# Key preparation in the prologue: rebuilding the stacked key rows on another engine, with the prologue loads and key items reordered to match

A Trainium2 kernel in raw Bass, reviewed for correctness before it was run.

## The reference

~~~python
import numpy as np
import jax
import jax.numpy as jnp
def _softmax(x, axis=-1):
    return jax.nn.softmax(x, axis=axis)
def _gelu(x):
    return jax.nn.gelu(x, approximate=True)
def _silu(x):
    return jax.nn.silu(x)
def _sigmoid(x):
    return jax.nn.sigmoid(x)
def _layernorm(x, axis=-1, eps=1e-05):
    m = jnp.mean(x, axis=axis, keepdims=True)
    v = jnp.var(x, axis=axis, keepdims=True)
    return (x - m) / jnp.sqrt(v + eps)
def _scatter_add(tgt, idx, src, axis=0):
    return tgt.at[idx].add(src)
def _segment_sum(src, seg, n):
    return jax.ops.segment_sum(src, seg, n)
kernel_name = 'mk_xattn_seq_d1_seqx_r2_e184a8'
def setup_inputs(seed: int=0):
    np.random.seed(seed)
    _w = jnp.asarray
    def _rec_inputs():
        import jax
        import jax.numpy as jnp
        _rk = jax.random.key(seed)
        x = -0.0001108 + 0.9999 * jax.random.normal(jax.random.fold_in(_rk, 1), (2, 2048, 640), jnp.float32)
        _lenS = 2048 - jax.random.randint(jax.random.fold_in(_rk, 7), (2,), 0, max(1, 2048 // 4) + 1, jnp.int32)
        _lenS2 = 154 - jax.random.randint(jax.random.fold_in(_rk, 8), (2,), 0, max(1, 154 // 4) + 1, jnp.int32)
        _ctx_2048P = jax.random.normal(jax.random.fold_in(_rk, 11), (2, 16, 1024), jnp.float32)
        _ctx_2048c = jax.random.dirichlet(jax.random.fold_in(_rk, 511), 0.3 * jnp.ones((16,), jnp.float32), (2, 154))
        _ctx_2048t = jnp.einsum('bsk,bkd->bsd', _ctx_2048c, _ctx_2048P)
        _ctx_2048t = _ctx_2048t * jax.lax.rsqrt(jnp.mean(jnp.square(_ctx_2048t)) + 1e-12) * 0.953939
        ctx_2048 = -0.000395056 + 1.00006 * (_ctx_2048t + 0.3 * jax.random.normal(jax.random.fold_in(_rk, 611), (2, 154, 1024), jnp.float32))
        return (x, ctx_2048)
    x, ctx_2048 = _rec_inputs()
    def _L0_xattn_setup():
        import jax, jax.numpy as jnp
        import numpy as np
        NUM_HEADS = 20
        TEXT_LEN = 77
        IP_SCALE = 1.0
        def _attend(q, k, v, sm_scale):
            scores = jnp.einsum('bhsd,bhld->bhsl', q, k) * sm_scale
            probs = jax.nn.softmax(scores, axis=-1)
            return jnp.einsum('bhsl,bhld->bhsd', probs, v)
        def _split_heads(x, h):
            b, s, c = x.shape
            return x.reshape(b, s, h, c // h).transpose(0, 2, 1, 3)
        def _merge_heads(x):
            b, h, s, d = x.shape
            return x.transpose(0, 2, 1, 3).reshape(b, s, h * d)
        key = jax.random.key(seed)
        ks = jax.random.split(key, 8)
        B, S, C, CC, L = (8, 2048, 640, 1024, TEXT_LEN + 4)
        sd_q = 1.0 / np.sqrt(C)
        sd_kv = 1.0 / np.sqrt(CC)
        return {'hidden_states': jax.random.normal(ks[0], (B, S, C), jnp.float32), 'encoder_hidden_states': jax.random.normal(ks[1], (B, L, CC), jnp.float32), 'Wq': jax.random.normal(ks[2], (C, C), jnp.float32) * sd_q, 'Wk': jax.random.normal(ks[3], (C, CC), jnp.float32) * sd_kv, 'Wv': jax.random.normal(ks[4], (C, CC), jnp.float32) * sd_kv, 'Wk_ip': jax.random.normal(ks[5], (C, CC), jnp.float32) * sd_kv, 'Wv_ip': jax.random.normal(ks[6], (C, CC), jnp.float32) * sd_kv, 'Wo': jax.random.normal(ks[7], (C, C), jnp.float32) * sd_q, 'bo': jnp.zeros((C,), jnp.float32)}
    _L0_xattn_all = _L0_xattn_setup()
    _L0_xattn_in = {k: v for k, v in _L0_xattn_all.items() if k in ('Wq', 'Wk', 'Wv', 'Wk_ip', 'Wv_ip', 'Wo', 'bo')}
    del _L0_xattn_all
    return {'x': x, 'ctx_2048': ctx_2048, 'L0_xattn_Wq': _L0_xattn_in['Wq'], 'L0_xattn_Wk': _L0_xattn_in['Wk'], 'L0_xattn_Wv': _L0_xattn_in['Wv'], 'L0_xattn_Wk_ip': _L0_xattn_in['Wk_ip'], 'L0_xattn_Wv_ip': _L0_xattn_in['Wv_ip'], 'L0_xattn_Wo': _L0_xattn_in['Wo'], 'L0_xattn_bo': _L0_xattn_in['bo']}
def reference(x, ctx_2048, L0_xattn_Wq, L0_xattn_Wk, L0_xattn_Wv, L0_xattn_Wk_ip, L0_xattn_Wv_ip, L0_xattn_Wo, L0_xattn_bo):
    import jax
    import jax.numpy as jnp
    def _L0_xattn_ref(hidden_states, encoder_hidden_states, Wq, Wk, Wv, Wk_ip, Wv_ip, Wo, bo):
        import jax, jax.numpy as jnp
        import numpy as np
        NUM_HEADS = 20
        TEXT_LEN = 77
        IP_SCALE = 1.0
        def _attend(q, k, v, sm_scale):
            scores = jnp.einsum('bhsd,bhld->bhsl', q, k) * sm_scale
            probs = jax.nn.softmax(scores, axis=-1)
            return jnp.einsum('bhsl,bhld->bhsd', probs, v)
        def _split_heads(x, h):
            b, s, c = x.shape
            return x.reshape(b, s, h, c // h).transpose(0, 2, 1, 3)
        def _merge_heads(x):
            b, h, s, d = x.shape
            return x.transpose(0, 2, 1, 3).reshape(b, s, h * d)
        residual = hidden_states
        B, S, C = hidden_states.shape
        H = NUM_HEADS
        D = C // H
        sm_scale = 1.0 / jnp.sqrt(jnp.asarray(D, hidden_states.dtype))
        text = encoder_hidden_states[:, :TEXT_LEN, :]
        ip = encoder_hidden_states[:, TEXT_LEN:, :]
        q = _split_heads(hidden_states @ Wq.T, H)
        k = _split_heads(text @ Wk.T, H)
        v = _split_heads(text @ Wv.T, H)
        out_text = _merge_heads(_attend(q, k, v, sm_scale))
        k_ip = _split_heads(ip @ Wk_ip.T, H)
        v_ip = _split_heads(ip @ Wv_ip.T, H)
        out_ip = _merge_heads(_attend(q, k_ip, v_ip, sm_scale))
        out = out_text + IP_SCALE * out_ip
        out = out @ Wo.T + bo
        return out + residual
    x = _L0_xattn_ref(x, ctx_2048, L0_xattn_Wq, L0_xattn_Wk, L0_xattn_Wv, L0_xattn_Wk_ip, L0_xattn_Wv_ip, L0_xattn_Wo, L0_xattn_bo)
    return x
_drawn_inputs = setup_inputs
def setup_inputs(seed=0):
    import zlib
    import numpy as np
    out = dict(_drawn_inputs(seed))
    spreads = {'L0_xattn_bo': (0.0, 0.1)}
    factors = {}
    for name, (base, spread) in spreads.items():
        noise = np.random.default_rng([zlib.crc32(name.encode()), seed]).standard_normal(out[name].shape)
        drawn = base * np.exp(spread * noise) if base else spread * noise
        out[name] = jnp.asarray(drawn.astype(out[name].dtype))
    for name, factor in factors.items():
        out[name] = (out[name] * factor).astype(out[name].dtype)
    return out
~~~

## The kernel before

This version passed the check below.

Parts that the change does not touch are left out, as marked.

~~~python
from contextlib import ExitStack
import numpy as np
import concourse.bass as bass
from concourse import mybir
ACT = mybir.ActivationFunctionType
ALU = mybir.AluOpType
AXIS = mybir.AxisListType
F32 = mybir.dt.float32
F32R = mybir.dt.float32r
P = 128
BATCHES, SEQ, C, CTX_C = 2, 2048, 640, 1024
HEADS, KEYS, BRANCHES = 20, 77, 2
D = C // HEADS
SCALE = float(np.float32(1.0) / np.sqrt(np.float32(D)))
GROUP = P // D
GROUPS = C // P
CTX_CHUNKS = CTX_C // P
N = 256
SUB = N // P
TILES = BATCHES * SEQ // N
STEPS = TILES // BATCHES
UNITS = TILES * GROUPS
BLK = GROUP * KEYS
SHIFT_ROW = 3 * D
STACK = SHIFT_ROW + BRANCHES
MAXES = SUB * BRANCHES
A_ITEMS = MAXES + 1
SPREAD_LAG = 5
OUT_LAG = 10
HALF = D // 2
WARM_UP = 7
PIECES = [(0, 1), (1, 2), (2, 4), (4, 6), (6, 8)]
DMA = 16
class Unit:
    def __init__(self, t, c):
        carry, c = divmod(c, GROUPS * BATCHES)
        self.t, self.c = t + carry, c
        self.batch, self.g = divmod(c, GROUPS)
        self.slot = c % 2
        self.fixed = isinstance(self.t, int)
# ... lines 41 to 55 left out
def build(nc, x_d, ctx_d, wq_d, wk_d, wv_d, wo_d, bo_d, out_d):
    with ExitStack() as stack:
        def sbuf(name, shape, dt=F32, scope=stack):
            return scope.enter_context(nc.sbuf_tensor(name, shape, dt))
        def psum(name):
            return stack.enter_context(nc.psum_tensor(name, [P, 512], F32))
        def sem(name):
            return stack.enter_context(nc.semaphore(name))
# ... lines 64 to 69 left out
        wo_lo = sbuf("wo_lo", [P, GROUPS, C], F32R)
        k_stack = sbuf("k_stack", [P, BRANCHES, HEADS, BATCHES, KEYS], F32R)
        k_diag = sbuf("k_diag", [P, BRANCHES, GROUPS, BATCHES, GROUP, KEYS], F32R)
        v = sbuf("v", [P, BRANCHES, BATCHES, C])
        bo = sbuf("bo", [P, GROUPS])
# ... lines 75 to 109 left out
        bo_loaded = sem("bo_loaded")
        ctx_loaded = [[sem(f"ctx_loaded{br}_{n}") for n in range(len(PIECES))] for br in range(BRANCHES)]
        wk_loaded = [[sem(f"wk_loaded{br}_{n}") for n in range(len(PIECES))] for br in range(BRANCHES)]
        wv_loaded = [[sem(f"wv_loaded{br}_{n}") for n in range(len(PIECES))] for br in range(BRANCHES)]
        wq_hi_done, wq_lo_done = sem("wq_hi_done"), sem("wq_lo_done")
        wo_hi_done, wo_lo_done = sem("wo_hi_done"), sem("wo_lo_done")
# ... lines 116 to 119 left out
        rows_picked = sem("rows_picked")
        k_acc = sem("k_acc")
        k_hi_done = sem("k_hi_done")
        k_lo_done = sem("k_lo_done")
        k_copied = [sem(f"k_copied{n}") for n in range(2)]
        v_acc = sem("v_acc")
        v_kept = [sem(f"v_kept{n}") for n in range(2)]
# ... lines 127 to 129 left out
        probs_zeroed = sem("probs_zeroed")
        x_hi_done, x_lo_done = sem("x_hi_done"), sem("x_lo_done")
        q_acc = sem("q_acc")
        q_hi_done = sem("q_hi_done")
        q_top_done = sem("q_top_done")
        q_low_done = sem("q_low_done")
        q_third = [sem(f"q_third{s}") for s in range(2)]
        a_ready, a_drained = sem("a_ready"), sem("a_drained")
        max_in = [sem(f"max_in{s}") for s in range(2)]
        b_ready, b_drained = sem("b_ready"), sem("b_drained")
        pv_ready = sem("pv_ready")
        pv_drained = sem("pv_drained")
        inv_done = sem("inv_done")
        sums_kept = sem("sums_kept")
        inv_spread = sem("inv_spread")
        out_ready = sem("out_ready")
        scaled_done = sem("scaled_done")
        y_done = sem("y_done")
        y_added = sem("y_added")
        last_added = sem("last_added")
        attn_done = sem("attn_done")
        attn_hi_done, attn_lo_done = sem("attn_hi_done"), sem("attn_lo_done")
        res_loaded = [sem(f"res_loaded{m}") for m in range(GROUPS)]
        stored = sem("stored")
        INV_STEPS = 3
        K_ITEMS = BRANCHES * GROUPS
        k_banks = [a_ps, b_ps]
        v_banks = [[pv_ps, sum_ps], b_ps]
        turn_banks = [x_ps, pv_ps, sum_ps]
        def group_cols(g):
            return slice(g // 2 * BATCHES * KEYS, (g // 2 + 1) * BATCHES * KEYS)
        LAST = Unit(STEPS - 1, GROUPS)
        last_out = [x_ps, pv_ps, x_ps, pv_ps, x_ps, *a_ps, *b_ps, q_ps]
        LAST_CHUNKS = [LAST.plus(m) for m in range(-GROUPS, GROUPS)]
        def last_place(c):
            return x_raw[:, c.g, :] if c.number() >= LAST.number() else res[:, c.g, :]
        block = stack.enter_context(nc.Block())
        def stages(emit):
            def pair(t):
                for c in range(GROUPS * BATCHES):
                    emit(Unit(t, c))
            pair(0)
            with emit.engine.Fori(1, STEPS - 1) as t:
                pair(t)
            pair(STEPS - 1)
        @block.sync
        def _(sp):
            def pieces(weights, br, loaded, with_ctx=False):
                w = stage[br][:].rearrange("p (k c) -> p k c", k=CTX_CHUNKS)
                for n, (first, end) in enumerate(PIECES):
                    if with_ctx:
                        sp.dma_start(ctx[:, br, first:end], ctx_d[:, br, first:end]).then_inc(ctx_loaded[br][n], DMA)
                    sp.dma_start(w[:, first:end], weights[br, :, first:end]).then_inc(loaded[br][n], DMA)
            pieces(wk_d, 0, wk_loaded, with_ctx=True)
            pieces(wk_d, 1, wk_loaded, with_ctx=True)
            sp.dma_start(wq_raw[:], wq_d).then_inc(wq_loaded, DMA)
            sp.dma_start(x_raw[:], x_d[0, 0]).then_inc(x_loaded, DMA)
            sp.dma_start(bo[:], bo_d).then_inc(bo_loaded, DMA)
            sp.wait_ge(k_acc, 1)
            pieces(wv_d, 0, wv_loaded)
            sp.wait_ge(k_acc, 2)
            pieces(wv_d, 1, wv_loaded)
            sp.dma_start(wo_raw[:], wo_d).then_inc(wo_loaded, DMA)
            sp.wait_ge(x_lo_done, 1)
            sp.dma_start(x_raw[:], x_d[0, 1]).then_inc(x_loaded, DMA)
            def maxima(u):
                wait(sp, a_drained, u.number(A_ITEMS, A_ITEMS))
                for br in range(BRANCHES):
                    sp.dma_start(q_stack[SHIFT_ROW + br:SHIFT_ROW + br + 1, u.slot].bitcast(F32),
                                 max_rows[br * SUB * GROUP:(br + 1) * SUB * GROUP, u.slot, :].bitcast(F32)
                                 ).then_inc(max_in[u.slot], DMA)
            def store(c):
                wait(sp, y_added, c.number(1, 1))
                sp.dma_start(out_d[c.t, c.batch, :, c.g, :], res[:, c.g, :]).then_inc(stored, DMA)
            def load_residual(c):
                wait(sp, stored, c.number(DMA, (1 - GROUPS) * DMA))
                if c.fixed and c.number() == 0:
                    sp.wait_ge(v_acc, BRANCHES)
                sp.dma_start(res[:, c.g, :], x_d[c.t, c.batch, :, c.g, :]).then_inc(res_loaded[c.g], DMA)
            def third_block(u):
                wait(sp, q_top_done, u.number(1, 1))
                sp.dma_start(q_stack[2 * D:3 * D, u.slot].bitcast(F32),
                             q_stack[0:D, u.slot].bitcast(F32)).then_inc(q_third[u.slot], DMA)
            def emit(u):
                ahead = u.tile_plus(2)
                if u.plus(1).exists():
                    maxima(u.plus(1))
                if u.plus(2).exists():
                    third_block(u.plus(2))
                if u.plus(-OUT_LAG).exists():
                    store(u.plus(-OUT_LAG))
                if u.plus(GROUPS - OUT_LAG).exists():
                    load_residual(u.plus(GROUPS - OUT_LAG))
                if u.g == 2 and ahead.exists():
                    wait(sp, x_lo_done, u.tile(1, 2))
                    sp.dma_start(x_raw[:], x_d[ahead.t, ahead.batch]).then_inc(x_loaded, DMA)
            third_block(Unit(0, 0))
            maxima(Unit(0, 0))
            third_block(Unit(0, 1))
            emit.engine = sp
            stages(emit)
            for n, c in enumerate(LAST_CHUNKS):
                sp.wait_ge(last_added, n + 1)
                sp.dma_start(out_d[c.t, c.batch, :, c.g, :], last_place(c)).then_inc(stored, DMA)
            sp.wait_ge(stored, TILES * GROUPS * DMA)
        @block.gpsimd
        def _(pool):
            nc.gpsimd.memset(ident[:], 0.0).then_inc(consts, 1)
            pool.wait_ge(consts, 1)
            nc.gpsimd.affine_select(out=ident[:], in_=ident[:], compare_op=ALU.not_equal, fill=1.0, base=0,
                                    pattern=[[-1, P]], channel_multiplier=1).then_inc(consts, 1)
            nc.gpsimd.memset(sum_one[:], 0.0).then_inc(consts, 1)
            nc.gpsimd.memset(sum_first[:], 1.0).then_inc(consts, 1)
            pool.wait_ge(consts, 4)
            nc.gpsimd.memset(sum_one[:, D - 1:2 * D:HALF], 1.0).then_inc(consts, 1)
            for c in (0, HALF):
                nc.gpsimd.memset(sum_first[:, c + 1:c + BRANCHES * GROUPS], 0.0).then_inc(consts, 1)
            nc.gpsimd.memset(k_diag[:, 1].bitcast(F32), 0.0).then_inc(zeroed, 1)
            nc.gpsimd.memset(spread[:].bitcast(F32), 0.0).then_inc(consts, 1)
            for step, row in enumerate((0, HALF)):
                pool.wait_ge(consts, 8 + step)
                nc.gpsimd.affine_select(out=spread[:], in_=spread[:], compare_op=ALU.not_equal, fill=1.0, base=-row,
                                        pattern=[[-1, BRANCHES * GROUPS], [-D, GROUP], [0, D]],
                                        channel_multiplier=1).then_inc(consts, 1)
            def split_x(u):
                wait(pool, x_hi_done, u.tile(1, 1))
                nc.gpsimd.tensor_tensor(x_lo[:, u.batch], x_raw[:], x_hi[:, u.batch].bitcast(F32),
                                        ALU.subtract).then_inc(x_lo_done, 1)
            def add_branches(u):
                wait(pool, scaled_done, u.number(1, 1))
                s = u.slot
                nc.gpsimd.tensor_tensor(scaled[:, s, 0:N], scaled[:, s, 0:N], scaled[:, s, N:2 * N],
                                        ALU.add).then_inc(attn_done, 1)
            def attn_low(u):
                wait(pool, attn_hi_done, u.number(1, 1))
                nc.gpsimd.tensor_tensor(attn_lo[:, u.batch, u.g, :], scaled[:, u.slot, 0:N], attn_hi[:, u.batch, u.g, :].bitcast(F32),
                                        ALU.subtract).then_inc(attn_lo_done, 1)
            def add_residual(c):
                wait(pool, y_done, c.number(1, 1))
                wait(pool, res_loaded[c.g], c.tile(DMA, DMA))
                nc.gpsimd.tensor_tensor(res[:, c.g, :], y[:, c.slot, :], res[:, c.g, :], ALU.add).then_inc(y_added, 1)
            def emit(u):
                ahead, norm, chunk = u.tile_plus(1), u.plus(-1 - SPREAD_LAG), u.plus(-OUT_LAG)
                if norm.exists():
                    add_branches(norm)
                    attn_low(norm)
                if u.g == 1 and ahead.exists() and not (u.fixed and u.number() == 1):
                    split_x(ahead)
                if chunk.exists():
                    add_residual(chunk)
            split_x(Unit(0, 0))
            split_x(Unit(0, GROUPS))
            emit.engine = pool
            stages(emit)
            add_branches(LAST.plus(-1))
            attn_low(LAST.plus(-1))
            add_branches(LAST)
            for g in range(GROUPS):
                if g + 1 < GROUPS:
                    add_branches(LAST.plus(g + 1))
                attn_low(LAST.plus(g))
        @block.scalar
        def _(act):
            def q_high(u):
                wait(act, q_acc, u.number(1, 1))
                wait(act, a_ready, u.number(A_ITEMS, -A_ITEMS))
                wait(act, q_low_done, u.number(1, -1))
                nc.scalar.activation(q_hi[:, u.slot, :], q_ps[:, 0:N], ACT.Copy).then_inc(q_hi_done, 1)
            def q_top(u, heads):
                wait(act, b_ready, u.number(GROUP, -GROUP))
                wait(act, q_hi_done, u.number(1, 1))
                for j in heads:
                    done = nc.scalar.activation(q_stack[0:D, u.slot, j, :],
                                                q_hi[j * D:(j + 1) * D, u.slot, :].bitcast(F32), ACT.Copy)
                    if j == GROUP - 1:
                        done.then_inc(q_top_done, 1)
            def exp(u, j):
                wait(act, b_ready, u.number(GROUP, j + 1))
                if j == 0:
                    wait(act, pv_ready, u.number())
                nc.scalar.activation(probs[0:KEYS, j, :], b_ps[j % 2][0:KEYS, :], ACT.Exp).then_inc(b_drained, 1)
            def keep_pv(u):
                wait(act, pv_ready, u.number(1, 1))
                wait(act, scaled_done, u.number(1, 1 - SPREAD_LAG))
                nc.scalar.activation(pv_sb[:, u.g, :], pv_ps[:], ACT.Copy).then_inc(pv_drained, 1)
            def split_x(u):
                wait(act, x_loaded, u.tile(DMA, DMA))
                wait(act, q_acc, u.number(1, -GROUPS))
                nc.scalar.activation(x_hi[:, u.batch], x_raw[:], ACT.Copy).then_inc(x_hi_done, 1)
            def keep_sums(u):
                wait(act, pv_ready, u.number(1, GROUPS))
                wait(act, inv_done, u.tile(INV_STEPS))
                nc.scalar.activation(inv[:], sum_ps[:, 0:N], ACT.Copy).then_inc(sums_kept, 1)
            def add_bias(c):
                wait(act, out_ready, c.number(1, 1))
                nc.scalar.activation(y[:, c.slot, :], x_ps[:, 0:N], ACT.Identity, bias=bo[:, c.g:c.g + 1]).then_inc(y_done, 1)
            def attn_high(u):
                wait(act, attn_done, u.number(1, 1))
                nc.scalar.activation(attn_hi[:, u.batch, u.g, :], scaled[:, u.slot, 0:N], ACT.Copy).then_inc(attn_hi_done, 1)
            def emit(u):
                before, ahead, nxt = u.tile_plus(-1), u.tile_plus(2), u.plus(2)
                norm, chunk = u.plus(-1 - SPREAD_LAG), u.plus(-OUT_LAG)
                exp(u, 0)
                exp(u, 1)
                if u.plus(-1).exists():
                    keep_pv(u.plus(-1))
                if u.g == 0 and before.exists():
                    keep_sums(before)
                exp(u, 2)
                if norm.exists():
                    attn_high(norm)
                exp(u, 3)
                if nxt.exists():
                    q_high(nxt)
                    q_top(nxt, range(GROUP))
                if chunk.exists():
                    add_bias(chunk)
                if u.g == GROUPS - 1 and ahead.exists():
                    split_x(ahead)
                if u.fixed and u.number() == 0:
                    split_x(Unit(0, GROUPS))
                if u.fixed and u.number() in range(GROUPS):
                    weight_high(wo_hi[:, u.g], wo_raw[:, u.g], wo_loaded, wo_hi_done)
            def weight_high(hi, raw, loaded, done):
                act.wait_ge(loaded, DMA)
                nc.scalar.activation(hi, raw, ACT.Copy).then_inc(done, 1)
            def keys_high(item):
                br, g = divmod(item, GROUPS)
                act.wait_ge(k_acc, br + 1)
                if g >= 2:
                    act.wait_ge(k_lo_done, item - 1)
                for j in range(GROUP):
                    rows = slice(j * D, (j + 1) * D)
                    done = nc.scalar.activation(
                        k_diag[rows, br, g, :, j, :],
                        k_banks[br][g % 2][rows, group_cols(g)].rearrange("p (b n) -> p b n", b=BATCHES),
                        ACT.Copy, scale=SCALE)
                done.then_inc(k_hi_done, 1)
                act.wait_ge(k_hi_done, item + 1)
                for j in range(GROUP):
                    nc.scalar.activation(k_stack[0:D, br, g * GROUP + j],
                                         k_diag[j * D:(j + 1) * D, br, g, :, j, :].bitcast(F32),
                                         ACT.Copy).then_inc(k_copied[0], 1)
            def keep_v(br):
                act.wait_ge(v_acc, br + 1)
                nc.scalar.activation(v_chan[br][:, 0::2],
                                     v_banks[br][0][:, 0:3 * BATCHES * KEYS].rearrange("p (g n) -> p g n", g=3),
                                     ACT.Copy).then_inc(v_kept[0], 1)
            def place_v(item):
                br, g = divmod(item, GROUPS)
                act.wait_ge(v_turned, item + 1)
                nc.scalar.activation(v[0:KEYS, br, :, g * P:(g + 1) * P],
                                     turn_banks[item % 3][0:KEYS, 0:BATCHES * P].rearrange("p (b c) -> p b c", b=BATCHES),
                                     ACT.Copy).then_inc(v_done[0], 1)
            act.wait_ge(consts, 2)
            act.wait_ge(shift_done, 1)
            for br in range(BRANCHES):
                nc.scalar.activation(k_stack[SHIFT_ROW:STACK, br], k_stack[SHIFT_ROW:STACK, br].bitcast(F32), ACT.Copy,
                                     scale=ident[SHIFT_ROW:STACK, SHIFT_ROW + br:SHIFT_ROW + br + 1]).then_inc(rows_picked, 1)
            act.wait_ge(zeroed, 2)
            for item in range(GROUPS):
                keys_high(item)
            weight_high(wq_hi[:], wq_raw[:], wq_loaded, wq_hi_done)
            split_x(Unit(0, 0))
            for item in range(GROUPS, K_ITEMS):
                keys_high(item)
            keep_v(0)
            q_high(Unit(0, 0))
            q_top(Unit(0, 0), range(GROUP))
            act.wait_ge(v_zeroed, 1)
            for item in range(0, GROUPS, 2):
                place_v(item)
            keep_v(1)
            q_high(Unit(0, 1))
            for item in range(GROUPS + 1, K_ITEMS, 2):
                place_v(item)
            q_top(Unit(0, 1), range(GROUP))
            act.wait_ge(probs_zeroed, 1)
            act.wait_ge(bo_loaded, DMA)
            emit.engine = act
            stages(emit)
            keep_pv(LAST.plus(GROUPS - 1))
            keep_sums(LAST)
            for g in range(-1, GROUPS):
                attn_high(LAST.plus(g))
        @block.vector
        def _(dve):
            nc.vector.memset(k_diag[:, 0].bitcast(F32), 0.0).then_inc(zeroed, 1)
            nc.vector.memset(k_stack[SHIFT_ROW:STACK].bitcast(F32), -1.0).then_inc(shift_done, 1)
            nc.vector.memset(v[64:P], 0.0).then_inc(v_zeroed, 1)
            dve.wait_ge(consts, 2)
            nc.vector.tensor_reduce(low_rows[:], ident[:].rearrange("p (j d) -> p j d", j=GROUP)[:, :, HALF:], AXIS.XY,
                                    ALU.add, negate=True).then_inc(low_rows_done, 1)
            def weight_low(hi, raw, lo, hi_done, count, done):
                dve.wait_ge(hi_done, count)
                nc.vector.tensor_tensor(lo, raw, hi.bitcast(F32), ALU.subtract).then_inc(done, 1)
            def q_low(u):
                wait(dve, q_hi_done, u.number(1, 1))
                wait(dve, b_ready, u.number(GROUP, -GROUP))
                for j in range(GROUP):
                    rows = slice(j * D, (j + 1) * D)
                    done = nc.vector.tensor_tensor(q_stack[D:2 * D, u.slot, j, :], q_ps[rows, 0:N],
                                                   q_hi[rows, u.slot, :].bitcast(F32), ALU.subtract)
                done.then_inc(q_low_done, 1)
            def max_piece(u, k):
                item = u.number(A_ITEMS, k)
                sub, br = divmod(k, BRANCHES)
                wait(dve, a_ready, u.number(A_ITEMS, k + 1))
                bank = a_ps[(u.c * A_ITEMS + k) % 2]
                nc.vector.tensor_reduce(row_max[:, u.slot, br, :, sub],
                                        bank[:, 0:BLK].rearrange("p (j n) -> p j n", j=GROUP), AXIS.X,
                                        ALU.max).then_inc(a_drained, 1)
# ... lines 442 to 446 left out
            def invert_sums(u):
                wait(dve, sums_kept, u.tile(1, 1))
                nc.vector.reciprocal(inv[:], inv[:]).then_inc(inv_done, 1)
                wait(dve, inv_spread, u.number())
                wait(dve, inv_done, u.tile(INV_STEPS, 1))
                nc.vector.tensor_copy(inv_hi[:], inv[:]).then_inc(inv_done, 1)
                wait(dve, inv_done, u.tile(INV_STEPS, 2))
# ... lines 454 to 459 left out
                nc.vector.tensor_tensor(scaled[:, u.slot, :], bank[:], pv_sb[:, u.g, :],
                                        ALU.mult).then_inc(scaled_done, 1)
            def finish_last(n):
                c = LAST_CHUNKS[n]
                dve.wait_ge(out_ready, c.number(1, 1))
                if c.number() < LAST.number():
                    dve.wait_ge(res_loaded[c.g], c.tile(DMA, DMA))
                nc.vector.scalar_tensor_tensor(out=last_place(c), in0=last_out[n][:, 0:N], scalar=bo[:, c.g:c.g + 1],
                                               in1=last_place(c), op0=ALU.add, op1=ALU.add).then_inc(last_added, 1)
            def emit(u):
                norm, nxt = u.plus(-1 - SPREAD_LAG), u.plus(1)
                if norm.exists():
                    normalise(norm)
                if nxt.exists():
                    for k in range(MAXES):
                        max_piece(nxt, k)
                    max_turned(nxt)
                if u.g == 0 and u.tile_plus(-1).exists():
                    invert_sums(u.tile_plus(-1))
                if u.plus(2).exists():
                    q_low(u.plus(2))
                if u.fixed and u.number() in range(GROUPS):
                    weight_low(wo_hi[:, u.g], wo_raw[:, u.g], wo_lo[:, u.g], wo_hi_done, u.g + 1, wo_lo_done)
            def keys_low(item):
                br, g = divmod(item, GROUPS)
                dve.wait_ge(k_hi_done, item + 1)
                for j in range(GROUP):
                    rows = slice(j * D, (j + 1) * D)
                    done = nc.vector.scalar_tensor_tensor(
                        out=k_stack[2 * D:3 * D, br, g * GROUP + j],
                        in0=k_banks[br][g % 2][rows, group_cols(g)].rearrange("p (b n) -> p b n", b=BATCHES),
                        scalar=SCALE, in1=k_diag[rows, br, g, :, j, :].bitcast(F32), op0=ALU.mult, op1=ALU.subtract)
                done.then_inc(k_lo_done, 1)
                for j in range(GROUP):
                    nc.vector.tensor_copy(k_stack[D:2 * D, br, g * GROUP + j],
                                          k_diag[j * D:(j + 1) * D, br, g, :, j, :].bitcast(F32)).then_inc(k_copied[1], 1)
            def keep_v(br):
                dve.wait_ge(v_acc, br + 1)
                nc.vector.tensor_copy(v_chan[br][:, 1::2],
                                      v_banks[br][1][:, 0:2 * BATCHES * KEYS].rearrange("p (g n) -> p g n", g=2)
                                      ).then_inc(v_kept[1], 1)
            def place_v(item):
                br, g = divmod(item, GROUPS)
                dve.wait_ge(v_turned, item + 1)
                nc.vector.tensor_copy(v[0:KEYS, br, :, g * P:(g + 1) * P],
                                      turn_banks[item % 3][0:KEYS, 0:BATCHES * P].rearrange("p (b c) -> p b c", b=BATCHES)
                                      ).then_inc(v_done[1], 1)
            for item in range(GROUPS):
                keys_low(item)
            weight_low(wq_hi[:], wq_raw[:], wq_lo[:], wq_hi_done, 1, wq_lo_done)
            for item in range(GROUPS, K_ITEMS):
                keys_low(item)
            keep_v(0)
            q_low(Unit(0, 0))
            nc.vector.memset(probs[64:P], 0.0).then_inc(probs_zeroed, 1)
            for k in range(MAXES):
                max_piece(Unit(0, 0), k)
            dve.wait_ge(v_zeroed, 1)
            max_turned(Unit(0, 0))
            for item in range(1, GROUPS, 2):
                place_v(item)
            keep_v(1)
            place_v(GROUPS)
            q_low(Unit(0, 1))
            for item in range(GROUPS + 2, K_ITEMS, 2):
                place_v(item)
            dve.wait_ge(bo_loaded, DMA)
            dve.wait_ge(low_rows_done, 1)
            emit.engine = dve
            stages(emit)
            normalise(LAST.plus(-1))
            invert_sums(LAST)
            finish_last(0)
            normalise(LAST, sum_ps)
            for n in (1, 2):
                finish_last(n)
            for g in (1, 2, 3):
                normalise(LAST.plus(g), sum_ps)
                if g + 2 < GROUPS:
                    finish_last(g + 2)
            normalise(LAST.plus(4), sum_ps)
            for n in range(GROUPS, 2 * GROUPS):
                finish_last(n)
        @block.tensor
        def _(pe):
            PASSES = 3
            def three_pass(out, hi, lo, moving_hi, moving_lo):
                passes = [(hi, moving_hi), (lo, moving_hi), (hi, moving_lo)]
                steps = [(*p, k) for p in passes for k in range(GROUPS - 1)] + [(*p, GROUPS - 1) for p in passes]
                for n, (w, m, k) in enumerate(steps):
                    yield lambda w=w, m=m, k=k, n=n: nc.tensor.matmul(
                        out, w(k), m(k), start=(n == 0), stop=(n == len(steps) - 1), skip_group_check=True)
            def project_q(u):
                cols = slice(u.g * P, (u.g + 1) * P)
                steps = list(three_pass(q_ps[:, 0:N], lambda k: wq_hi[:, k, cols], lambda k: wq_lo[:, k, cols],
                                        lambda k: x_hi[:, u.batch, k, :], lambda k: x_lo[:, u.batch, k, :]))
                def first():
                    if u.g == 0:
                        wait(pe, x_lo_done, u.tile(1, 1))
                    wait(pe, q_low_done, u.number())
                    steps[0]()
                return [first, *steps[1:-1], lambda: steps[-1]().then_inc(q_acc, 1)]
            def max_scores(u, k):
                sub, br = divmod(k, BRANCHES)
                if k == 0:
                    wait(pe, q_hi_done, u.number(1, 1))
                wait(pe, a_drained, u.number(A_ITEMS, k - 1))
                nc.tensor.matmul(a_ps[(u.c * A_ITEMS + k) % 2][:, 0:BLK], q_hi[:, u.slot, sub * P:(sub + 1) * P],
                                 k_diag[:, br, u.g, u.batch].rearrange("p j n -> p (j n)"),
                                 start=True, stop=True).then_inc(a_ready, 1)
            def turn_maxima(u):
# ... lines 571 to 573 left out
            def scores(u, j):
# ... lines 575 to 579 left out
                for br in range(BRANCHES):
                    done = nc.tensor.matmul(b_ps[j % 2][0:KEYS, br * N:(br + 1) * N],
                                            k_stack[0:STACK, br, u.g * GROUP + j, u.batch, :],
                                            q_stack[0:STACK, u.slot, j, :], start=True, stop=True)
                done.then_inc(b_ready, 1)
            def row_sums(u):
                wait(pe, b_drained, u.number(GROUP, GROUP))
                if u.g == 0:
                    wait(pe, sums_kept, u.tile())
                if u.fixed and u.number() == 0:
                    for n in range(2):
                        pe.wait_ge(v_done[n], K_ITEMS // 2)
                for br in range(BRANCHES):
                    c = BRANCHES * u.g + br
                    first = c == 0
                    for j in range(GROUP):
                        nc.tensor.matmul(sum_ps[j * D:(j + 1) * D, 0:N],
                                         sum_first[:] if first else sum_one[:, D - 1 - c:2 * D - 1 - c],
                                         probs[:, j, br * N:(br + 1) * N], start=first,
                                         stop=(c == BRANCHES * GROUPS - 1), skip_group_check=True)
            def weigh_values(u):
# ... lines 601 to 613 left out
            def spread_inverse(u):
                if u.g == 0:
                    wait(pe, inv_done, u.tile(INV_STEPS, INV_STEPS))
# ... lines 617 to 619 left out
            def project_out(c, bank=x_ps):
# ... lines 621 to 625 left out
                def run(n):
# ... lines 627 to 635 left out
                    done = steps[n]()
                    if n == len(steps) - 1:
                        done.then_inc(out_ready, 1)
                return [lambda n=n: run(n) for n in range(len(steps))]
            def end_last_tiles():
                def spread_last(g):
                    if g == 0:
                        pe.wait_ge(inv_done, LAST.tile(INV_STEPS, INV_STEPS))
# ... lines 644 to 646 left out
                def grow(k):
                    pe.wait_ge(attn_hi_done, LAST.number(1, k + 1))
                    chunks = [(bank[:, 0:N], slice(m * P, (m + 1) * P)) for m, bank in enumerate(last_out[GROUPS:])]
                    for out, cols in chunks:
                        for w in (wo_hi, wo_lo):
                            nc.tensor.matmul(out, w[:, k, cols], attn_hi[:, LAST.batch, k, :],
                                             start=(k == 0 and w is wo_hi), stop=False, skip_group_check=True)
                    pe.wait_ge(attn_lo_done, LAST.number(1, k + 1))
                    for out, cols in chunks:
                        done = nc.tensor.matmul(out, wo_hi[:, k, cols], attn_lo[:, LAST.batch, k, :], start=False,
                                                stop=(k == GROUPS - 1), skip_group_check=True)
                        if k == GROUPS - 1:
# ... lines 659 to 707 left out
            def project_ctx(banks, weights_loaded, br, chunks, done_sem):
                w = stage[br][:].rearrange("p (k c) -> p k c", k=CTX_CHUNKS)
                for k in chunks:
                    for n, (first, _) in enumerate(PIECES):
                        if k == first:
                            pe.wait_ge(ctx_loaded[br][n], DMA)
                            pe.wait_ge(weights_loaded[br][n], DMA)
# ... lines 715 to 720 left out
            def turn_v(item):
                br, g = divmod(item, GROUPS)
                pe.wait_ge(v_kept[g % 2], br + 1)
                if item >= 3:
# ... lines 725 to 732 left out
            for br in range(BRANCHES):
                project_ctx(k_banks[br], wk_loaded, br, range(CTX_CHUNKS), k_acc)
            project_ctx(v_banks[0], wv_loaded, 0, range(CTX_CHUNKS), v_acc)
            pe.wait_ge(wq_lo_done, 1)
            for step in project_q(Unit(0, 0)):
                step()
            pe.wait_ge(k_lo_done, K_ITEMS)
            pe.wait_ge(consts, 10)
            first = Unit(0, 0)
            for chunks, between in (
                    (range(0, 4), [lambda: max_scores(first, 0), lambda: max_scores(first, 1)]),
                    (range(4, 5), [lambda: max_scores(first, 2), lambda: max_scores(first, 3)]),
                    (range(5, 6), [lambda: turn_maxima(first), lambda: turn_v(0), lambda: turn_v(1)]),
                    (range(6, 7), [lambda: turn_v(2), lambda: turn_v(3), lambda: turn_v(4)]),
                    (range(7, 8), project_q(Unit(0, 1)))):
                project_ctx(v_banks[1], wv_loaded, 1, chunks, v_acc)
                for step in between:
                    step()
            for item in range(GROUPS, K_ITEMS):
                turn_v(item)
            for n in range(2):
                pe.wait_ge(k_copied[n], K_ITEMS * GROUP)
            pe.wait_ge(rows_picked, BRANCHES)
            emit.engine = pe
            stages(emit)
            end_last_tiles()
def kernel(x, ctx_2048, L0_xattn_Wq, L0_xattn_Wk, L0_xattn_Wv, L0_xattn_Wk_ip, L0_xattn_Wv_ip, L0_xattn_Wo, L0_xattn_bo):
# ... lines 760 to 774 left out
    }
    nc = bacc.Bacc("TRN2", target_bir_lowering=False, num_devices=1)
    args = [nc.dram_tensor(name, a.shape, mybir.dt.from_np(a.dtype), kind="ExternalInput").ap()
            for name, a in arrays.items()]
    out = nc.dram_tensor("y_out", (STEPS, BATCHES, P, GROUPS, N), F32, kind="ExternalOutput").ap()
# ... lines 780 to 783 left out
~~~

## The change

The change shortens the prologue of the cross-attention kernel. The copies of the rounded keys into the top block of `k_stack` move from the Scalar engine to GpSimd in a new `keys_top`, so the Scalar engine goes straight to its next key item without waiting on itself. The first pieces of the value weights are loaded ahead of `wq_raw` and `x_raw` once the first key projection has finished. One key item of the second branch is done before the query-weight split on the Scalar and Vector engines, and before the x split on GpSimd, to fill the time until those loads arrive.

~~~diff
--- before.py
+++ after.py
@@ -173,21 +173,23 @@
                 pair(t)
             pair(STEPS - 1)
         @block.sync
         def _(sp):
-            def pieces(weights, br, loaded, with_ctx=False):
+            def pieces(weights, br, loaded, parts=range(len(PIECES)), with_ctx=False):
                 w = stage[br][:].rearrange("p (k c) -> p k c", k=CTX_CHUNKS)
-                for n, (first, end) in enumerate(PIECES):
+                for n in parts:
+                    first, end = PIECES[n]
                     if with_ctx:
                         sp.dma_start(ctx[:, br, first:end], ctx_d[:, br, first:end]).then_inc(ctx_loaded[br][n], DMA)
                     sp.dma_start(w[:, first:end], weights[br, :, first:end]).then_inc(loaded[br][n], DMA)
             pieces(wk_d, 0, wk_loaded, with_ctx=True)
             pieces(wk_d, 1, wk_loaded, with_ctx=True)
+            sp.wait_ge(k_acc, 1)
+            pieces(wv_d, 0, wv_loaded, range(3))
             sp.dma_start(wq_raw[:], wq_d).then_inc(wq_loaded, DMA)
             sp.dma_start(x_raw[:], x_d[0, 0]).then_inc(x_loaded, DMA)
+            pieces(wv_d, 0, wv_loaded, range(3, len(PIECES)))
             sp.dma_start(bo[:], bo_d).then_inc(bo_loaded, DMA)
-            sp.wait_ge(k_acc, 1)
-            pieces(wv_d, 0, wv_loaded)
             sp.wait_ge(k_acc, 2)
             pieces(wv_d, 1, wv_loaded)
             sp.dma_start(wo_raw[:], wo_d).then_inc(wo_loaded, DMA)
             sp.wait_ge(x_lo_done, 1)
@@ -276,9 +278,19 @@
                 if u.g == 1 and ahead.exists() and not (u.fixed and u.number() == 1):
                     split_x(ahead)
                 if chunk.exists():
                     add_residual(chunk)
+            def keys_top(item):
+                br, g = divmod(item, GROUPS)
+                pool.wait_ge(k_hi_done, item + 1)
+                for j in range(GROUP):
+                    nc.gpsimd.tensor_copy(k_stack[0:D, br, g * GROUP + j],
+                                          k_diag[j * D:(j + 1) * D, br, g, :, j, :].bitcast(F32)).then_inc(k_copied[0], 1)
+            for item in range(GROUPS + 1):
+                keys_top(item)
             split_x(Unit(0, 0))
+            for item in range(GROUPS + 1, K_ITEMS):
+                keys_top(item)
             split_x(Unit(0, GROUPS))
             emit.engine = pool
             stages(emit)
             add_branches(LAST.plus(-1))
@@ -364,13 +376,8 @@
                         k_diag[rows, br, g, :, j, :],
                         k_banks[br][g % 2][rows, group_cols(g)].rearrange("p (b n) -> p b n", b=BATCHES),
                         ACT.Copy, scale=SCALE)
                 done.then_inc(k_hi_done, 1)
-                act.wait_ge(k_hi_done, item + 1)
-                for j in range(GROUP):
-                    nc.scalar.activation(k_stack[0:D, br, g * GROUP + j],
-                                         k_diag[j * D:(j + 1) * D, br, g, :, j, :].bitcast(F32),
-                                         ACT.Copy).then_inc(k_copied[0], 1)
             def keep_v(br):
                 act.wait_ge(v_acc, br + 1)
                 nc.scalar.activation(v_chan[br][:, 0::2],
                                      v_banks[br][0][:, 0:3 * BATCHES * KEYS].rearrange("p (g n) -> p g n", g=3),
@@ -386,13 +393,13 @@
             for br in range(BRANCHES):
                 nc.scalar.activation(k_stack[SHIFT_ROW:STACK, br], k_stack[SHIFT_ROW:STACK, br].bitcast(F32), ACT.Copy,
                                      scale=ident[SHIFT_ROW:STACK, SHIFT_ROW + br:SHIFT_ROW + br + 1]).then_inc(rows_picked, 1)
             act.wait_ge(zeroed, 2)
-            for item in range(GROUPS):
+            for item in range(GROUPS + 1):
                 keys_high(item)
             weight_high(wq_hi[:], wq_raw[:], wq_loaded, wq_hi_done)
             split_x(Unit(0, 0))
-            for item in range(GROUPS, K_ITEMS):
+            for item in range(GROUPS + 1, K_ITEMS):
                 keys_high(item)
             keep_v(0)
             q_high(Unit(0, 0))
             q_top(Unit(0, 0), range(GROUP))
@@ -503,12 +510,12 @@
                 dve.wait_ge(v_turned, item + 1)
                 nc.vector.tensor_copy(v[0:KEYS, br, :, g * P:(g + 1) * P],
                                       turn_banks[item % 3][0:KEYS, 0:BATCHES * P].rearrange("p (b c) -> p b c", b=BATCHES)
                                       ).then_inc(v_done[1], 1)
-            for item in range(GROUPS):
+            for item in range(GROUPS + 1):
                 keys_low(item)
             weight_low(wq_hi[:], wq_raw[:], wq_lo[:], wq_hi_done, 1, wq_lo_done)
-            for item in range(GROUPS, K_ITEMS):
+            for item in range(GROUPS + 1, K_ITEMS):
                 keys_low(item)
             keep_v(0)
             q_low(Unit(0, 0))
             nc.vector.memset(probs[64:P], 0.0).then_inc(probs_zeroed, 1)
~~~

## The check

The check is the build for the chip, then a run in the instruction-level simulator with its race detector on. The run must end, and the outputs must be finite and agree with the reference within bounds. The ways it can end:

A. it passes
B. a data race: two accesses to the same memory (SBUF, PSUM or DRAM) that nothing orders, a PSUM bank conflict among them
C. a semaphore race: a wait that different increments can meet, or an increment or clear that is not ordered with a wait and can change what the wait sees
D. deadlock or hang: instructions wait on each other for ever, whether the build finds the cycle, the simulator stops, or the run times out
E. NaN or inf turns up in an output or on the way
F. wrong values: finite, but they differ from the reference by more than the check allows
G. a read of memory that was never written or still holds another tile's data, or an access out of bounds
H. the build refuses the kernel: no space, an operand or instruction that the hardware rules do not allow, or a check of the builder such as low-precision accumulation
I. the chip stops the program with an error

## The review, before the run

**`k_diag` to `k_stack[0:D]`, now on GpSimd.** The Scalar engine writes `k_diag` in `keys_high`, and the fourth write carries `done.then_inc(k_hi_done, 1)`. `keys_top` opens with `pool.wait_ge(k_hi_done, item + 1)`, the same condition under which `keys_low` already reads all four blocks. After the zero fill, `k_diag` has no writer other than `keys_high`, so the new reader meets no later write. GpSimd's own `k_diag[:, 1]` memset is ordered by `act.wait_ge(zeroed, 2)` and then `k_hi_done`.

**Readers of `k_stack`.** PE reads it in `scores`, after `pe.wait_ge(k_copied[n], K_ITEMS * GROUP)`, which is 40. GpSimd gives 6 × 4 increments before `split_x(Unit(0, 0))` and 4 × 4 after it, 40 in all. The Scalar engine no longer increments `k_copied[0]`, so the total has one source. The Vector engine writes rows 32–95 and the shift rows are 96–97, so GpSimd's rows 0–31 are disjoint from both.

**The dropped self-wait.** `act.wait_ge(k_hi_done, item + 1)` protected only the Scalar engine's own read of `k_diag`, and that read is gone.

PSUM bank spacing does not depend on it. The PSUM page of the Trainium skill says two engines on one bank and quadrant collide even when both only read. Item g shares a bank with item g−2, and `act.wait_ge(k_lo_done, item - 1)` makes items up to g−2 finish first. Items 5 and 6 use the two `b_ps` banks while the Vector engine may still be in `a_ps`. Item 7 waits for `k_lo_done` 6, which covers item 5. Reuse of `a_ps` and `b_ps` by PE still waits for `k_lo_done` 10.

**Loads.**
- `stage[0]` is overwritten only after `sp.wait_ge(k_acc, 1)`, as before, and `stage[1]` only after `k_acc` 2.
- Parts 0–2 and 3–4 cover all five pieces once each, each with its own semaphore at 16.
- `wq_raw`, `x_raw` and `bo` only move later, and their readers wait on `wq_loaded`, `x_loaded` and `bo_loaded`.
- Some SBUF buffers may share space in parts not shown. No access starts earlier than its old data dependence allowed.

**Deadlock.**
- Besides `consts` 2, `k_acc` 1 and 2 need only the key weights and contexts, all issued before the first sync wait.
- The Scalar engine takes items 0–5, then `wq_hi`, then the x split. The Vector engine takes items 0–5, then `wq_lo`. GpSimd takes items 0–5, then the low half of x. The three orders agree.
- Item 5 needs `k_acc` 2, which depends on none of `wq_raw`, `x_raw` or `wq_lo`.
- PE waits for `wq_lo_done` only after both key projections and the first value projection.
- GpSimd's items 6–9 need `k_hi_done` 7–10. The Scalar engine reaches these after its x split, with `k_lo_done` waits that the Vector engine meets before `wq_lo` for item 7 and after it for items 8 and 9.
- The second `split_x` on GpSimd waits for a Scalar split in unit 0. PE starts unit 0 after `k_copied`, and GpSimd has finished all ten items by then.

**Semaphore counts.** `k_hi_done` has one incrementing engine and rises in program order, so the new waiter cannot be satisfied by another item's increment.

**Numerics.** `k_diag` already holds values rounded to float32r. Copying them through an F32 view into an F32R tensor cannot change them, and the Vector engine's `tensor_copy` into `k_stack[D:2 * D]` uses the same dtypes.

**Least trusted place.** `nc.gpsimd.tensor_copy` reads partitions `j * D:(j + 1) * D` and writes partitions 0–31. No other GpSimd instruction shown moves data between quadrants, and the Trainium skill's GPSIMD Engine Reference ties each core to its own 16 partitions. The starts are 0, 32, 64 and 96 with 32 partitions, both operands are [32, 2, 77] in SBUF, and dim 0 steps one row. No rule in that page forbids such an operand pair. Its warning about consecutive GpSimd instructions does not apply, because the source was last written by the Scalar engine and a semaphore wait stands between.

Chances: A 0.87, B 0.03, C 0.01, D 0.02, E 0.01, F 0.02, G 0.01, H 0.03, I 0.00.

Forecast: A

## The result

The version failed with a data race.

~~~text
RaceCondition: Serialization hazard (Pool instruction with Q7 core 2 reading SBUF partitions 32-47 then Pool instruction with Q7 core 0 reading SBUF partitions 32-47): the earlier instruction is Pool instruction #16 and engine Pool is only synchronized with Pool instructions through #15 when the current instruction issues; two Q7 cores both reading, or both writing, the same 16 SBUF partitions at the same time can corrupt data and hang the Pool engine (seen on trn2 hardware). Make the Pool engine wait for the earlier instruction's completion before it issues the current one.
Earlier instruction:
I-552 :  PL TensorScalarAffineSelect out=[dt.float32r@spread_set:[[1280, 128], [1, 1280]]] in=[R[Pool_val_1065353216_553], dt.float32r@spread_set:[[1280, 128], [1, 1280]]] base=-16 pattern=[[-1, 10], [-32, 4], [0, 32]] channel_multiplier=1 compare_op=AluOpType.not_equal fill_value=nan  update:S[consts]++1
Current instruction:
I-557 :  PL TensorCopy out=[dt.float32r@k_stack_set+154:[[6160, 32], [1, 154]]] in=[dt.float32@k_diag_set+197197:[[6160, 32], [308, 2], [1, 77]]]  update:S[k_copied0]++1
~~~

## The repair

A later version passed the same check. Against the failing version:

~~~diff
--- before.py
+++ after.py
@@ -273,29 +273,19 @@
             def emit(u):
                 ahead, norm, chunk = u.tile_plus(1), u.plus(-1 - SPREAD_LAG), u.plus(-OUT_LAG)
                 if norm.exists():
                     add_branches(norm)
                     attn_low(norm)
                 if u.g == 1 and ahead.exists() and not (u.fixed and u.number() == 1):
                     split_x(ahead)
                 if chunk.exists():
                     add_residual(chunk)
-            def keys_top(item):
-                br, g = divmod(item, GROUPS)
-                pool.wait_ge(k_hi_done, item + 1)
-                for j in range(GROUP):
-                    nc.gpsimd.tensor_copy(k_stack[0:D, br, g * GROUP + j],
-                                          k_diag[j * D:(j + 1) * D, br, g, :, j, :].bitcast(F32)).then_inc(k_copied[0], 1)
-            for item in range(GROUPS + 1):
-                keys_top(item)
             split_x(Unit(0, 0))
-            for item in range(GROUPS + 1, K_ITEMS):
-                keys_top(item)
             split_x(Unit(0, GROUPS))
             emit.engine = pool
             stages(emit)
             add_branches(LAST.plus(-1))
             attn_low(LAST.plus(-1))
             add_branches(LAST)
             for g in range(GROUPS):
                 if g + 1 < GROUPS:
                     add_branches(LAST.plus(g + 1))
@@ -371,41 +361,53 @@
                 if g >= 2:
                     act.wait_ge(k_lo_done, item - 1)
                 for j in range(GROUP):
                     rows = slice(j * D, (j + 1) * D)
                     done = nc.scalar.activation(
                         k_diag[rows, br, g, :, j, :],
                         k_banks[br][g % 2][rows, group_cols(g)].rearrange("p (b n) -> p b n", b=BATCHES),
                         ACT.Copy, scale=SCALE)
                 done.then_inc(k_hi_done, 1)
+            def keys_top(item):
+                br, g = divmod(item, GROUPS)
+                act.wait_ge(k_hi_done, item + 1)
+                for j in range(GROUP):
+                    nc.scalar.activation(k_stack[0:D, br, g * GROUP + j],
+                                         k_diag[j * D:(j + 1) * D, br, g, :, j, :].bitcast(F32),
+                                         ACT.Copy).then_inc(k_copied[0], 1)
             def keep_v(br):
                 act.wait_ge(v_acc, br + 1)
                 nc.scalar.activation(v_chan[br][:, 0::2],
                                      v_banks[br][0][:, 0:3 * BATCHES * KEYS].rearrange("p (g n) -> p g n", g=3),
                                      ACT.Copy).then_inc(v_kept[0], 1)
             def place_v(item):
                 br, g = divmod(item, GROUPS)
                 act.wait_ge(v_turned, item + 1)
                 nc.scalar.activation(v[0:KEYS, br, :, g * P:(g + 1) * P],
                                      turn_banks[item % 3][0:KEYS, 0:BATCHES * P].rearrange("p (b c) -> p b c", b=BATCHES),
                                      ACT.Copy).then_inc(v_done[0], 1)
             act.wait_ge(consts, 2)
             act.wait_ge(shift_done, 1)
             for br in range(BRANCHES):
                 nc.scalar.activation(k_stack[SHIFT_ROW:STACK, br], k_stack[SHIFT_ROW:STACK, br].bitcast(F32), ACT.Copy,
                                      scale=ident[SHIFT_ROW:STACK, SHIFT_ROW + br:SHIFT_ROW + br + 1]).then_inc(rows_picked, 1)
             act.wait_ge(zeroed, 2)
-            for item in range(GROUPS + 1):
+            text_items, ip_items = range(GROUPS), range(GROUPS, K_ITEMS)
+            for item in text_items:
+                keys_high(item)
+            for item in text_items:
+                keys_top(item)
+            for item in ip_items:
                 keys_high(item)
             weight_high(wq_hi[:], wq_raw[:], wq_loaded, wq_hi_done)
             split_x(Unit(0, 0))
-            for item in range(GROUPS + 1, K_ITEMS):
-                keys_high(item)
+            for item in ip_items:
+                keys_top(item)
             keep_v(0)
             q_high(Unit(0, 0))
             q_top(Unit(0, 0), range(GROUP))
             act.wait_ge(v_zeroed, 1)
             for item in range(0, GROUPS, 2):
                 place_v(item)
             keep_v(1)
             q_high(Unit(0, 1))
             for item in range(GROUPS + 1, K_ITEMS, 2):
@@ -491,37 +493,44 @@
                 br, g = divmod(item, GROUPS)
                 dve.wait_ge(k_hi_done, item + 1)
                 for j in range(GROUP):
                     rows = slice(j * D, (j + 1) * D)
                     done = nc.vector.scalar_tensor_tensor(
                         out=k_stack[2 * D:3 * D, br, g * GROUP + j],
                         in0=k_banks[br][g % 2][rows, group_cols(g)].rearrange("p (b n) -> p b n", b=BATCHES),
                         scalar=SCALE, in1=k_diag[rows, br, g, :, j, :].bitcast(F32), op0=ALU.mult, op1=ALU.subtract)
                 done.then_inc(k_lo_done, 1)
+            def keys_second(item):
+                br, g = divmod(item, GROUPS)
                 for j in range(GROUP):
                     nc.vector.tensor_copy(k_stack[D:2 * D, br, g * GROUP + j],
                                           k_diag[j * D:(j + 1) * D, br, g, :, j, :].bitcast(F32)).then_inc(k_copied[1], 1)
             def keep_v(br):
                 dve.wait_ge(v_acc, br + 1)
                 nc.vector.tensor_copy(v_chan[br][:, 1::2],
                                       v_banks[br][1][:, 0:2 * BATCHES * KEYS].rearrange("p (g n) -> p g n", g=2)
                                       ).then_inc(v_kept[1], 1)
             def place_v(item):
                 br, g = divmod(item, GROUPS)
                 dve.wait_ge(v_turned, item + 1)
                 nc.vector.tensor_copy(v[0:KEYS, br, :, g * P:(g + 1) * P],
                                       turn_banks[item % 3][0:KEYS, 0:BATCHES * P].rearrange("p (b c) -> p b c", b=BATCHES)
                                       ).then_inc(v_done[1], 1)
-            for item in range(GROUPS + 1):
+            text_items, ip_items = range(GROUPS), range(GROUPS, K_ITEMS)
+            for item in text_items:
+                keys_low(item)
+            for item in text_items:
+                keys_second(item)
+            for item in ip_items:
                 keys_low(item)
             weight_low(wq_hi[:], wq_raw[:], wq_lo[:], wq_hi_done, 1, wq_lo_done)
-            for item in range(GROUPS + 1, K_ITEMS):
-                keys_low(item)
+            for item in ip_items:
+                keys_second(item)
             keep_v(0)
             q_low(Unit(0, 0))
             nc.vector.memset(probs[64:P], 0.0).then_inc(probs_zeroed, 1)
             for k in range(MAXES):
                 max_piece(Unit(0, 0), k)
             dve.wait_ge(v_zeroed, 1)
             max_turned(Unit(0, 0))
             for item in range(1, GROUPS, 2):
                 place_v(item)
~~~

## Which parts matter

Each of these was run through the same check:

- only the part of the repair at lines 282 to 292 (from `def keys_top(item):`) of the failing version: deadlocked ("DeadlockException: Deadlock detected! / simulate(): machine quiescent with 24 timeline(s) still parked — deadlock: /   core 0 I-2008: parked on SemWait { wait: SyncWait { sync_type: semaphore, id: 164, ant_name: Some("a_ready"), wait_mode: sem_ge_imm, wait_value: Some(6), wait_reg: None }, receive_overhead_ns: 7 }")
- only the part of the repair at lines 380 to 380 (from `def keep_v(br):`) of the failing version: failed with a data race, as before
- only the part of the repair at lines 500 to 500 (from `for j in range(GROUP):`) of the failing version: failed with a data race, as before
- the repair without its part at lines 282 to 292 (from `def keys_top(item):`) of the failing version: failed with a data race, as before
- the repair without its part at lines 401 to 402 (from `for item in range(GROUPS + 1, K_ITEMS):`) of the failing version: failed with a data race ("PsumBankConflict: PSUM bank conflict (core 0): Activation READ(b_ps1) and the earlier DVE READ(b_ps1) both use PSUM bank 5, partitions 0-31, and nothing orders them: the earlier instruction is DVE instruction #57 and engine Activation is only synchronized with DVE instructions through #56. Two engines may not access one 2048-byte PSUM bank within the same 32-partition quadrant at the same time, reads included and whether or not their bytes overlap (here partitions 0-31 on DVE and 0-31 on Activation): the bank is one single-ported RAM per partition and th")
- the repair without its part at lines 514 to 518 (from `for item in range(GROUPS + 1):`) of the failing version: deadlocked ("DeadlockException: Deadlock detected! / simulate(): machine quiescent with 32 timeline(s) still parked — deadlock: /   core 0 I-1958: parked on SemWait { wait: SyncWait { sync_type: semaphore, id: 134, ant_name: Some("wq_hi_done"), wait_mode: sem_ge_imm, wait_value: Some(1), wait_reg: None }, receive_overhead_ns: 7 }")

## Why

**The fault.** The added `keys_top` makes GpSimd copy between partition ranges: `nc.gpsimd.tensor_copy(k_stack[0:D, br, g * GROUP + j],` reads `k_diag[j * D:(j + 1) * D, ...]`.

A `k_diag` row holds 2·5·2·4·77 = 6160 elements. The reported source offset 197197 is 32·6160 + 77, and the output offset 154 is head 1. So the current instruction is `keys_top(0)` with `j == 1`. It reads partitions 32–63 and writes partitions 0–31. The message has core 0 reading partitions 32–47, so here core 0 works on the first 16 partitions of the source.

The earlier instruction has `base=-16`. It is the second `affine_select` on `spread`, with `row` equal to `HALF`. It spans all 128 partitions, so core 2 reads its own 32–47.

**Why nothing orders them.** The second `affine_select` raises `consts` to 10. GpSimd's last self-wait, `pool.wait_ge(consts, 8 + step)`, stops at 9.

The wait in front of the copy is `pool.wait_ge(k_hi_done, item + 1)`. Scalar reaches that increment after `consts` 2 and `zeroed` 2, so it proves completion only of earlier GpSimd instructions. Core 0 may therefore start the copy while core 2 is still in the `affine_select`. The copy with `j == 0` reads 0–31 through those partitions' own cores, so it does not clash.

Apart from the later copies behind the same `affine_select`, two further pairs have the same shape; the check stopped before either, so both are not run:
- `keys_top(5)` is followed by `split_x(Unit(0, 0))`.
- That `split_x` is followed by `keys_top(6)`, whose wait on `k_hi_done` 7 does not depend on `x_lo_done`.

**What removes it.** The part at lines 282 to 292 takes the copies off GpSimd. Without that part the rest of the repair gives the same race, so it is the cure. It is not a silencing, because none of the GpSimd instructions left in the code shown reads another core's partitions.

That part alone deadlocks:
- In code order PE has `pe.wait_ge(k_copied[n], K_ITEMS * GROUP)` before its `stages(emit)`. Nothing now increments `k_copied[0]`, so PE holds there.
- Vector, inside its own stages, waits for `a_ready` 6, the first score of unit 1. PE would produce it only in its stages, so Vector waits for PE.

In this repair the Scalar `keys_top` and its calls therefore supply those 40 increments.

**The other parts.** The parts at 380 and at 500, each alone, leave the race as it was. The 500 part splits `keys_second` out of `keys_low` and belongs to the new order, not to the race. The regrouped loops must change together:
- **Without 401–402**, Scalar runs `keys_high` again for items 6 to 9. The waits of the repeat are already met, so it reads `b_ps1` beside Vector, which gives the bank conflict.
- **Without 514–518**, Vector has `weight_low` (needing `wq_hi_done` 1) before `keys_low(6)`, while Scalar has `keys_high(8)` (needing `k_lo_done` 7) before `weight_high`. Each waits for the other.

**Not settled.** Restoring the four copies, with their `act.wait_ge(k_hi_done, item + 1)`, inside Scalar's `keys_high` and deleting the GpSimd ones looks like the smallest repair (not run). Keeping GpSimd would need waits on `consts` 10 before `keys_top(0)`, on `k_copied[0]` 24 before `split_x`, and on `x_lo_done` 1 before `keys_top(6)`, or explicit drains at those places (not run).

## On a chip

The tool message says two Q7 cores reading the same 16 partitions at once can corrupt data and hang the Pool engine, seen on trn2 hardware, so harm is possible. The Trainium skill's "GPSIMD Engine Reference" supports the missing order between cores, but it describes stale reads of written data, not two readers. Whether the flagged pair would really overlap in time is not shown.

## The review in hindsight

The review pointed at the right instruction under "Least trusted place" and then closed the doubt wrongly: "Its warning about consecutive GpSimd instructions does not apply, because the source was last written by the Scalar engine and a semaphore wait stands between."

Two things were assumed there. The first was that only the writer of the source bytes matters. The skill page's warning is about a read after another core's write, and the rule about two readers appears only in the tool message. The second was that the semaphore wait separates GpSimd instructions. It is a wait on `k_hi_done`, and beyond the `k_diag[:, 1]` memset the review did not trace what that wait proves about GpSimd's own earlier work.

The code shows the gap without a run. The last `affine_select` raises `consts` to 10, GpSimd's self-waits end at 9, and of the semaphores that GpSimd raises, Scalar waits only for `consts` 2 and `zeroed` 2 before `keys_high`. The next GpSimd instruction with a partition shift has core 0 in partitions that core 2 serves. Asking which GpSimd instructions could still be running at each `keys_top` and at the `split_x` between them would also have exposed the two places around `split_x(Unit(0, 0))`.

The count of 40 increments on `k_copied[0]` was right.

## What to carry to other kernels

When a copy that changes partitions moves to GpSimd, work out which core touches which 16 partitions, and list the GpSimd instructions on either side that touch the same ones, reads included. Of GpSimd's own work, a wait on another engine's semaphore covers only what that engine had already waited for, directly or through others. When such a copy moves off an engine again, move its increments too, or a later wait starves.
